# A change to a kernel

A Trainium2 kernel in raw Bass. Each change is traced through the code before it is run; then its result is given, and at the end why.

## The kernel

This version passes the check below. Parts that the changes do not touch are left out, as marked.

~~~python
from contextlib import ExitStack
import concourse.bass as bass
from concourse import mybir
F32 = mybir.dt.float32
F32R = mybir.dt.float32r
ALU = mybir.AluOpType
ACT = mybir.ActivationFunctionType
AX = mybir.AxisListType
P = 128
PI = 3.14159265358979
TWO_PI_A = 6.28125
TWO_PI_B = 2 * PI - TWO_PI_A
ROUND = 12582912.0
GONE = -3.0e38
LN_EPS = 1e-05
LRU_EPS = 1e-05
WEIGHT_EPS = 1e-20
ROUTED_SCALE = 2.5
TOP_GROUPS = 4
DVE_STEPS = ["stats", "mean_var", "xn", "choice", "pair_max", "quad_max", "quad_second", "group_max", "group_second",
             "group_score", "beats", "ties", "order", "rank", "group_mask", "masked", "masked_zero", "top8", "struck",
             "chosen", "chosen_sum", "sum_eps", "sum_inv", "weight", "weight_T"]
DRIVE_STEPS = ["in_im_sin", "in_im_cos", "in_re_cos", "in_re_sin", "scan_re", "scan_im"]
ACT_STEPS = ["x_T", "scores"]
NORM_STEPS = ["var_eps", "rstd"]
POOL_STEPS = ["skip", "turned_re", "turned_im", "re_cos", "im_sin", "h_re", "re_sin", "im_cos", "h_im"]
PE_STEPS = ["x_turn", "logits", "weight_turn"]
DRIVES = ["drive_im", "drive_re"]
POOL_SETUP = ["consts", "masks", "rates", "exponents", "powers", "one_e2", "one_e2_eps", "gamma"]
DVE_SETUP = ["gate_T", "angle", "turns", "whole_turns", "less_a", "less_b", "clamped", "size", "tables", "shared_lo", "lru_lo"]
ACT_SETUP = ["sin_cos", "shared_hi", "lru_hi"]
PE_SETUP = ["gate_turn", "shared_turn", "down_turn", "lru_turn"]
def after(eng, semaphore, steps, name, n=0):
    eng.wait_ge(semaphore, n * len(steps) + steps.index(name) + 1)
def build(nc, x, nu_log, theta_log, B_re, B_im, C_re, C_im, D_skip, gate_w, gate_bias,
          Wg, Wu, Wd, Sg, Su, Sd, out):
    BATCH, SEQ, D = x.shape
    E, I, _ = Wg.shape
    NG = 8
    PG = E // NG
    T = 512
    SUB = T // P
    NT = BATCH * SEQ // T
    NSEQ = T // SEQ
    R = P // E
    J = I // R
    SC = 2
    SH = Sg.shape[0] // SC
    U = J + SC
    LAG = 3
    HEAD = 5
    BUF = 2
    RING = 4
    LRU_AT = (36, 42)
    V = U + len(LRU_AT)
# ... lines 56 to 59 left out
    with ctx:
        def sb(name, shape, dt=F32):
            return ctx.enter_context(nc.sbuf_tensor(name, shape, dt))
        def pb(name):
            return ctx.enter_context(nc.psum_tensor(name, [P, 512], F32))
        def sem(name):
            return ctx.enter_context(nc.semaphore(name))
        with nc.sbuf_tensor("raw_wg", [P, J, D], F32) as raw_wg, nc.sbuf_tensor("raw_wu", [P, J, D], F32) as raw_wu, \
                nc.sbuf_tensor("raw_wd", [P, D, J], F32) as raw_wd:
# ... lines 69 to 86 left out
        before = sb("before", [P, NG, NG])
# ... lines 88 to 96 left out
        x_res = sb("x_res", [P, SUB, D])
        x_T = sb("x_T", [P, T])
        x_hi = sb("x_hi", [P, T], F32R)
        x_lo = sb("x_lo", [P, T], F32R)
        weight_T = sb("weight_T", [P, T])
        skip = sb("skip", [P, T])
        lru = sb("lru", [P, 4, T])
        small = sb("small", [P, 64])
        route = sb("route", [P, 7 * SUB * E])
        stats = small[:, 0:24].rearrange("p (s k) -> p s k", k=6)
        mv = small[:, 24:32].rearrange("p (s k) -> p s k", k=2)
        var_eps, rstd, w_sum, w_sum_eps, w_inv = (small[:, 32 + SUB * k:32 + SUB * (k + 1)] for k in range(5))
        h_parts = (lru[:, 0, :], lru[:, 2, :])
        y_T = lru[:, 0, :]
        (NU_LOG, THETA_LOG, DSKIP, NU, THETA, NEG_NU, DECAY, NEG_2NU, E2, ONE_E2, ONE_E2_EPS, GAMMA, BASE_E,
         HALF, HALF_PI) = range(15)
        def col(k):
            return cols[:, k:k + 1]
        def part(k):
            return route[:, k * SUB * E:(k + 1) * SUB * E]
        NSG = SUB * NG
        scores, choice = part(0), part(1)
        hi4, lo4 = (part(2)[:, k * NSG * 4:(k + 1) * NSG * 4].rearrange("p (g k) -> p g k", k=4) for k in range(2))
        hi2, mid2, low2, second2 = (part(3)[:, k * NSG * 2:(k + 1) * NSG * 2].rearrange("p (g k) -> p g k", k=2)
                                    for k in range(4))
        best, mid1, low1, second, score, rank, group_mask = (part(4)[:, k * NSG:(k + 1) * NSG] for k in range(7))
        top8 = part(4)[:, 7 * NSG:8 * NSG].rearrange("p (s k) -> p s k", k=8)
        beats, ties = (part(k).rearrange("p (g h) -> p g h", h=NG) for k in (5, 6))
        masked, masked_zero, struck, chosen = part(5), part(6), part(5), part(6)
        weight = route[:, 2 * SUB * E:4 * SUB * E].rearrange("p (s e r) -> p s e r", s=SUB, r=R)
        p_g = [pb(f"p_g{i}") for i in range(2)]
        p_u = [pb(f"p_u{i}") for i in range(2)]
        p_y = pb("p_y")
        p_a = pb("p_a")
        p_b = pb("p_b")
        p_c = pb("p_c")
        raw_lru = skip[:, :]
        x_res_flat = x_res[:, :, :].rearrange("p s d -> p (s d)")
        raw_gate = x_res_flat[0:E, 0:D]
        raw_sd = x_res_flat[:, D:D + SC * SH]
        raw_sg, raw_su = (lru[0:SH, k, SEQ:SEQ + SC * D].rearrange("p (c d) -> p c d", c=SC) for k in range(2))
        GROUP = 4
        groups = [(m, a) for a in range(0, J, GROUP) for m in range(2)]
        EARLY = 2
        turn_banks = [p_b, p_c]
        ROWS = 16
        pieces = range(0, D, ROWS)
        rates_in, gate_in, bias_in, lru_in, shared_in = (
            sem(s) for s in ("rates_in", "gate_in", "bias_in", "lru_in", "shared_in"))
        w_in = [sem(f"w_in{i}") for i in range(len(groups))]
        wd_in = [sem(f"wd_in{k}") for k in range(len(pieces))]
        x_loaded = sem("x_loaded")
        res_loaded = sem("res_loaded")
        stored = sem("stored")
        pool_setup, dve_setup, act_setup, pe_setup = (sem(f"{e}_setup") for e in ("pool", "dve", "act", "pe"))
        pool_step, dve_step, act_step, pe_step = (sem(f"{e}_step") for e in ("pool", "dve", "act", "pe"))
        pool_norm, pe_drive, dve_drive, x_hi_ready, x_lo_ready = (
            sem(s) for s in ("pool_norm", "pe_drive", "dve_drive", "x_hi_ready", "x_lo_ready"))
        w_turned, w_hi, w_lo = sem("w_turned"), sem("w_hi"), sem("w_lo")
        wd_hi, wd_lo = sem("wd_hi"), sem("wd_lo")
        g_ready, u_ready, silu_ready, up_ready, hid_ready, hi_ready, lo_ready, y_done = (
            sem(s) for s in ("g_ready", "u_ready", "silu_ready", "up_ready", "hid_ready", "hi_ready", "lo_ready",
                             "y_done"))
        y_moved, y_turned, out_ready = sem("y_moved"), sem("y_turned"), sem("out_ready")
        last_lo = sem("last_lo")
        def rows(j):
            return P if j >= SC else SH
        def half(n, h):
            return slice(h * n // 2, (h + 1) * n // 2)
        def place(j):
            return j + sum(j >= at for at in LRU_AT)
        lru_place = [at + r for r, at in enumerate(LRU_AT)]
        lru_behind = {at - 1: r for r, at in enumerate(LRU_AT)}
        def ring_free(eng, semaphore, n, q):
            if not first(n) or q >= RING:
                eng.wait_ge(semaphore, V * n + q - RING + 1)
        def first(n, tile=0):
            return isinstance(n, int) and n == tile
        def group_part(i, h):
            m, a = groups[i]
            return (wg, wu)[m][h][:, a * P:(a + GROUP) * P]
        def down_part(k, h):
            return wd[h][:, :].rearrange("p (j d) -> p d j", d=D)[:, pieces[k]:pieces[k] + ROWS, :]
        def raw_down(k):
            return raw_wd[:, pieces[k]:pieces[k] + ROWS, :]
        def turn_bank(i):
            return (p_g[1], p_u[1])[i] if i < EARLY else turn_banks[i % 2]
        turn_after = {j: i for j, i in enumerate(range(EARLY, 16))}
        turn_after.update({24 + 2 * k: i for k, i in enumerate(range(16, len(groups)))})
        block = ctx.enter_context(nc.Block())
        @block.sync
        def _(sp):
            sp.dma_start(x_in[:, :, :], x_tiles[0]).then_inc(x_loaded, 16)
            for k, v in ((NU_LOG, nu_log), (THETA_LOG, theta_log)):
                sp.dma_start(col(k), v.rearrange("(p o) -> p o", o=1)).then_inc(rates_in, 16)
            sp.dma_start(raw_gate, gate_w).then_inc(gate_in, 16)
            wide = [w.rearrange("e (r j) d -> (e r) j d", r=R) for w in (Wg, Wu)]
            def load_group(i):
                m, a = groups[i]
                sp.dma_start(raw_w[m][:, a:a + GROUP, :], wide[m][:, a:a + GROUP, :]).then_inc(w_in[i], 16)
            def load_down(k):
                d = pieces[k]
                for r in range(R):
                    sp.dma_start(raw_wd[r::R, d:d + ROWS, :],
                                 Wd[:, d:d + ROWS, r * J:(r + 1) * J]).then_inc(wd_in[k], 16)
            load_down(0)
            sp.dma_start(bias[:, :], gate_bias.partition_broadcast(P)).then_inc(bias_in, 16)
            load_group(0)
            load_group(1)
            load_down(1)
            for k, m in enumerate((B_re, B_im, C_re, C_im)):
                sp.dma_start(raw_lru[:, k * P:(k + 1) * P], m).then_inc(lru_in, 16)
            sp.dma_start(col(DSKIP), D_skip.rearrange("(p o) -> p o", o=1)).then_inc(lru_in, 16)
            load_down(2)
            sp.dma_start(raw_sg, Sg.rearrange("(c p) d -> p c d", c=SC)).then_inc(shared_in, 16)
            sp.dma_start(raw_su, Su.rearrange("(c p) d -> p c d", c=SC)).then_inc(shared_in, 16)
            sp.dma_start(raw_sd, Sd).then_inc(shared_in, 16)
            for k in range(3, len(pieces)):
                load_down(k)
            for i in range(EARLY, len(groups)):
                load_group(i)
            after(sp, pe_setup, PE_SETUP, "down_turn")
            sp.dma_start(x_res[:, :, :], x_tiles[0]).then_inc(res_loaded, 16)
            def store(n):
                sp.wait_ge(out_ready, n + 1)
                sp.dma_start(out_tiles[n], x_res[:, :, :]).then_inc(stored, 16)
            def load_x(n):
                after(sp, pe_step, PE_STEPS, "x_turn", n - 1)
                sp.dma_start(x_in[:, :, :], x_tiles[n]).then_inc(x_loaded, 16)
            def store_and_load_res(n):
                store(n)
                sp.wait_ge(stored, 16 * n + 16)
                sp.dma_start(x_res[:, :, :], x_tiles[n + 1]).then_inc(res_loaded, 16)
            load_x(1)
            with sp.Fori(0, NT - 2) as t:
                load_x(t + 2)
                store_and_load_res(t)
            store_and_load_res(NT - 2)
            for h in range(2):
                sp.wait_ge(out_ready, NT + h)
                sp.dma_start(out_tiles[NT - 1][:, half(SUB, h), :], x_res[:, half(SUB, h), :]).then_inc(stored, 16)
            sp.wait_ge(stored, 16 * (NT + 1))
        @block.gpsimd
        def _(pool):
            pool.memset(ident[:, :], 0.0)
            pool.memset(before[:, :, :], 1.0)
            pool.memset(minus_half[:, :], -0.5)
            pool.memset(eps[:, :], LN_EPS)
            pool.memset(col(BASE_E), 2.718281828459045)
            pool.memset(col(HALF), 0.5)
            pool.memset(col(HALF_PI), PI / 2)
            pool.iota(decay[:, :], [[1, SEQ]], base=0, channel_multiplier=0,
                      allow_small_or_imprecise_dtypes=True).then_inc(pool_setup, 1)
            after(pool, pool_setup, POOL_SETUP, "consts")
            pool.affine_select(out=ident[:, :], in_=ident[:, :], compare_op=ALU.not_equal, fill=1.0,
                               base=0, pattern=[[-1, P]], channel_multiplier=1)
            pool.affine_select(out=before[:, :, :], in_=before[:, :, :], compare_op=ALU.is_gt, fill=0.0,
                               base=0, pattern=[[1, NG], [-1, NG]], channel_multiplier=0).then_inc(pool_setup, 1)
            pool.wait_ge(rates_in, 32)
            pool.tensor_tensor(col(NU), col(BASE_E), col(NU_LOG), ALU.pow)
            pool.tensor_tensor(col(THETA), col(BASE_E), col(THETA_LOG), ALU.pow).then_inc(pool_setup, 1)
            def norm_scale(n):
                after(pool, dve_step, DVE_STEPS, "mean_var", n)
                pool.tensor_tensor(var_eps, mv[:, :, 1], eps[:, :], ALU.add).then_inc(pool_norm, 1)
                after(pool, pool_norm, NORM_STEPS, "var_eps", n)
                pool.tensor_tensor(rstd, var_eps, minus_half[:, :], ALU.pow).then_inc(pool_norm, 1)
# ... lines 263 to 275 left out
            def down_lo(k):
                pool.wait_ge(wd_hi, k + 1)
                pool.tensor_tensor(down_part(k, 1), raw_down(k),
                                   down_part(k, 0).bitcast(F32), ALU.subtract).then_inc(wd_lo, 1)
            def turned_re(n):
                after(pool, dve_drive, DRIVE_STEPS, "in_re_cos", n)
                pool.tensor_tensor(lru[:, 0, :], lru[:, 0, :], lru[:, 1, :], ALU.add).then_inc(pool_step, 1)
            def turned_im(n):
                after(pool, dve_drive, DRIVE_STEPS, "in_re_sin", n)
                pool.tensor_tensor(lru[:, 2, :], lru[:, 2, :], lru[:, 3, :], ALU.subtract).then_inc(pool_step, 1)
            def time(table):
                return table[:, :].unsqueeze(1).to_broadcast([P, NSEQ, SEQ])
            def by_time(a):
                return a.rearrange("p (s t) -> p s t", t=SEQ)
            def re_cos(n):
                after(pool, dve_drive, DRIVE_STEPS, "scan_re", n)
                pool.tensor_tensor(by_time(lru[:, 0, :]), by_time(lru[:, 1, :]), time(cos_t), ALU.mult).then_inc(pool_step, 1)
            def im_sin(n):
                after(pool, dve_drive, DRIVE_STEPS, "scan_im", n)
                pool.tensor_tensor(by_time(lru[:, 2, :]), by_time(lru[:, 3, :]), time(sin_t), ALU.mult).then_inc(pool_step, 1)
            def real_state(n):
                after(pool, pool_step, POOL_STEPS, "im_sin", n)
                pool.tensor_tensor(h_parts[0], lru[:, 0, :], lru[:, 2, :], ALU.subtract).then_inc(pool_step, 1)
            def re_sin(n):
                after(pool, pool_step, POOL_STEPS, "h_re", n)
                pool.tensor_tensor(by_time(lru[:, 2, :]), by_time(lru[:, 1, :]), time(sin_t), ALU.mult).then_inc(pool_step, 1)
            def im_cos(n):
                after(pool, pool_step, POOL_STEPS, "re_sin", n)
                pool.tensor_tensor(by_time(lru[:, 1, :]), by_time(lru[:, 3, :]), time(cos_t), ALU.mult).then_inc(pool_step, 1)
            def imaginary_state(n):
                after(pool, pool_step, POOL_STEPS, "im_cos", n)
                pool.tensor_tensor(h_parts[1], lru[:, 2, :], lru[:, 1, :], ALU.add).then_inc(pool_step, 1)
            def skipped(n):
                after(pool, act_step, ACT_STEPS, "x_T", n)
                if first(n):
                    after(pool, pe_setup, PE_SETUP, "lru_turn")
                    pool.wait_ge(lru_in, 16 * 5)
                else:
                    pool.wait_ge(y_moved, n)
                pool.tensor_tensor(skip[:, :], x_T[:, :], col(DSKIP).to_broadcast([P, T]), ALU.mult).then_inc(pool_step, 1)
            def lo(n, j):
                q, m = place(j), rows(j)
                if first(n, NT - 1) and j == U - 1:
                    return
                pool.wait_ge(hi_ready, V * n + q + 1)
                pool.tensor_tensor(hid_lo[0:m, q % RING, :], hid[0:m, q % RING, :],
# ... lines 322 to 330 left out
            def head(n):
                for j in range(HEAD):
                    lo(n, j)
                    if j == 2:
                        skipped(n)
            def rest(n, more):
                for j in range(HEAD, U):
                    lo(n, j)
                    if more and j == 8:
                        norm_scale(n + 1)
                    if j in recurrence:
                        recurrence[j](n)
            for k in range(len(pieces)):
                down_lo(k)
            pool.wait_ge(wd_lo, len(pieces))
            head(0)
            rest(0, True)
# ... lines 348 to 353 left out
        def _(act):
            act.preload_act_table(ACT.Sin)
            def sin_and_cos():
                after(act, dve_setup, DVE_SETUP, "size")
                act.activation(sin_t[:, :], lru[:, 2, 0:SEQ], ACT.Sin)
                act.activation(cos_t[:, :], lru[:, 3, 0:SEQ], ACT.Sin, scale=-1.0,
                               bias=col(HALF_PI)).then_inc(act_setup, 1)
            def lru_high():
                after(act, pe_setup, PE_SETUP, "lru_turn")
                act.copy(lru_w[0][:, 0:3 * P], p_a[:, 0:3 * P])
                act.activation(lru_w[0][:, 3 * P:4 * P], p_a[:, 3 * P:4 * P], ACT.Copy,
                               scale=-1.0).then_inc(act_setup, 1)
            def shared_high():
                after(act, pe_setup, PE_SETUP, "shared_turn")
                act.copy(sg[0][:, :], p_c[:, 0:SC * SH])
                act.copy(su[0][:, :], p_c[:, SC * SH:2 * SC * SH])
                after(act, pe_setup, PE_SETUP, "down_turn")
                act.copy(sd[0][:, :], p_y[0:SH, 0:SC * D]).then_inc(act_setup, 1)
            def x_transposed(n):
                after(act, pe_step, PE_STEPS, "x_turn", n)
                if not first(n):
                    after(act, pool_step, POOL_STEPS, "skip", n - 1)
                    act.wait_ge(x_lo_ready, n)
                act.copy(x_T[:, :], p_a[:, :]).then_inc(act_step, 1)
            def sigmoid(n):
                after(act, pe_step, PE_STEPS, "logits", n)
                if not first(n):
                    after(act, dve_step, DVE_STEPS, "chosen", n - 1)
                act.activation(scores, p_b[:, 0:SUB * E], ACT.Sigmoid).then_inc(act_step, 1)
            def x_high(n):
                after(act, act_step, ACT_STEPS, "x_T", n)
                if not first(n):
                    act.wait_ge(u_ready, U * n)
                act.copy(x_hi[:, :], x_T[:, :]).then_inc(x_hi_ready, 1)
            def silu(n, j):
                k, m = U * n + j, rows(j)
                act.wait_ge(g_ready, k + 1)
                act.activation(p_g[j % 2][0:m, :], p_g[j % 2][0:m, :], ACT.Silu).then_inc(silu_ready, 1)
            def hi(n, j):
                q, m = place(j), rows(j)
                act.wait_ge(hid_ready, U * n + j + 1)
                ring_free(act, y_done, n, q)
                act.copy(hid_hi[0:m, q % RING, :], hid[0:m, q % RING, :]).then_inc(hi_ready, 1)
                if j in lru_behind:
                    r = lru_behind[j]
                    q = lru_place[r]
                    after(act, pool_step, POOL_STEPS, ("h_re", "h_im")[r], n)
                    ring_free(act, y_done, n, q)
                    act.copy(hid_hi[:, q % RING, :], h_parts[r]).then_inc(hi_ready, 1)
            def group_hi(i):
                act.wait_ge(w_turned, i + 1)
                act.copy(group_part(i, 0), turn_bank(i)[:, :]).then_inc(w_hi, 1)
            def down_hi(k):
                act.wait_ge(wd_in[k], 16 * R)
                act.copy(down_part(k, 0), raw_down(k)).then_inc(wd_hi, 1)
            prepare = {14: x_transposed, 16: sigmoid}
            down_hi(0)
            x_transposed(0)
            x_high(0)
            sin_and_cos()
            sigmoid(0)
            down_hi(1)
            shared_high()
            group_hi(0)
            group_hi(1)
            down_hi(2)
            lru_high()
            act.preload_act_table(ACT.Silu)
            down_hi(3)
            silu(0, 0)
            down_hi(4)
            silu(0, 1)
            for k in range(5, len(pieces)):
                down_hi(k)
            for j in range(HEAD):
                if j >= 2:
                    silu(0, j)
                if j == 1:
                    act.wait_ge(wd_lo, (BUF + RING + 2) * T // (ROWS * J) + 1)
                if j == 3:
                    act.wait_ge(wd_lo, len(pieces))
                if j:
                    hi(0, j - 1)
                if j - 1 in turn_after:
                    group_hi(turn_after[j - 1])
            def rest(t, more):
                for j in range(HEAD, U):
                    silu(t, j)
                    if more and j == U - 1:
                        x_high(t + 1)
                    hi(t, j - 1)
                    if first(t) and j - 1 in turn_after:
                        group_hi(turn_after[j - 1])
                    if more and j in prepare:
                        prepare[j](t + 1)
            def head(t):
                silu(t + 1, 0)
                hi(t, U - 1)
                for j in range(1, HEAD):
                    silu(t + 1, j)
                    hi(t + 1, j - 1)
            rest(0, True)
            head(0)
            with act.Fori(1, NT - 1) as t:
                rest(t, True)
                head(t)
            rest(NT - 1, False)
            hi(NT - 1, U - 1)
        @block.vector
        def _(dve):
            setup_done = [0]
            def setup(ins):
                ins.then_inc(dve_setup, 1)
                setup_done[0] += 1
                dve.wait_ge(dve_setup, setup_done[0])
            def rotation():
                angle, turns, less = (lru[:, k, 0:SEQ] for k in range(3))
                size = lru[:, 3, 0:SEQ]
                after(dve, pool_setup, POOL_SETUP, "rates")
                setup(dve.tensor_scalar(angle, decay[:, :], col(THETA), None, ALU.mult))
                setup(dve.tensor_scalar(turns, angle, 1 / (2 * PI), ROUND, ALU.mult, ALU.add))
                setup(dve.tensor_scalar(turns, turns, ROUND, None, ALU.subtract))
                setup(dve.scalar_tensor_tensor(less, turns, -TWO_PI_A, angle, ALU.mult, ALU.add))
                setup(dve.scalar_tensor_tensor(less, turns, -TWO_PI_B, less, ALU.mult, ALU.add))
                setup(dve.tensor_scalar(less, less, 3.1415925, -3.1415925, ALU.min, ALU.max))
                setup(dve.scalar_tensor_tensor(size, less, -1.0, less, ALU.mult, ALU.max))
            def gate_in_place():
                after(dve, pe_setup, PE_SETUP, "gate_turn")
                setup(dve.tensor_copy(gate_T[:, :], p_c[:, 0:E]))
            def tables():
                after(dve, pool_setup, POOL_SETUP, "gamma")
                after(dve, act_setup, ACT_SETUP, "sin_cos")
                dve.tensor_scalar(gcos_t[:, :], cos_t[:, :], col(GAMMA), None, ALU.mult)
                dve.tensor_scalar(gsin_t[:, :], sin_t[:, :], col(GAMMA), None, ALU.mult)
                setup(dve.tensor_scalar(decay[:, :], decay[:, :], 0.0, col(DECAY), ALU.mult, ALU.add))
            def shared_low(n):
                after(dve, act_setup, ACT_SETUP, "shared_hi")
                dve.tensor_tensor(sg[1][:, :], p_c[:, 0:SC * SH], sg[0][:, :].bitcast(F32), ALU.subtract)
                dve.tensor_tensor(su[1][:, :], p_c[:, SC * SH:2 * SC * SH], su[0][:, :].bitcast(F32), ALU.subtract)
                dve.tensor_tensor(sd[1][:, :], p_y[0:SH, 0:SC * D], sd[0][:, :].bitcast(F32),
                                  ALU.subtract).then_inc(dve_setup, 1)
            def lru_low():
                after(dve, act_setup, ACT_SETUP, "lru_hi")
                hi_part, lo_part = lru_w
                dve.tensor_tensor(lo_part[:, 0:3 * P], p_a[:, 0:3 * P], hi_part[:, 0:3 * P].bitcast(F32), ALU.subtract)
                dve.scalar_tensor_tensor(lo_part[:, 3 * P:4 * P], p_a[:, 3 * P:4 * P], -1.0,
                                         hi_part[:, 3 * P:4 * P].bitcast(F32), ALU.mult,
                                         ALU.subtract).then_inc(dve_setup, 1)
            def group_lo(i):
                dve.wait_ge(w_hi, i + 1)
                dve.tensor_tensor(group_part(i, 1), turn_bank(i)[:, :], group_part(i, 0).bitcast(F32),
                                  ALU.subtract).then_inc(w_lo, 1)
            def time(table):
                return table[:, :].unsqueeze(1).to_broadcast([P, NSEQ, SEQ])
            def by_time(a):
                return a.rearrange("p (s t) -> p s t", t=SEQ)
            def done(name, n):
                after(dve, dve_step, DVE_STEPS, name, n)
            def norm_stats(n):
                dve.wait_ge(x_loaded, 16 * n + 16)
                for s in range(SUB):
                    last = dve.bn_stats(stats[:, s, :], x_in[:, s, :])
                last.then_inc(dve_step, 1)
            def norm_aggregate(n):
                for s in range(SUB):
                    last = dve.bn_aggr(mv[:, s, :], stats[:, s, :])
                last.then_inc(dve_step, 1)
            def normalise(n):
                after(dve, pool_norm, NORM_STEPS, "rstd", n)
                for s in range(SUB):
                    last = dve.tensor_scalar(x_in[:, s, :], x_in[:, s, :], mv[:, s, 0:1], rstd[:, s:s + 1],
                                             ALU.subtract, ALU.mult)
                last.then_inc(dve_step, 1)
            def in_re_cos(n):
                after(dve, pe_drive, DRIVES, "drive_re", n)
                dve.tensor_tensor(by_time(lru[:, 0, :]), by_time(p_a[:, :]), time(gcos_t), ALU.mult).then_inc(dve_drive, 1)
            def in_im_sin(n):
                after(dve, pe_drive, DRIVES, "drive_im", n)
                dve.tensor_tensor(by_time(lru[:, 1, :]), by_time(p_c[:, :]), time(gsin_t), ALU.mult).then_inc(dve_drive, 1)
            def in_im_cos(n):
                dve.tensor_tensor(by_time(lru[:, 2, :]), by_time(p_c[:, :]), time(gcos_t), ALU.mult).then_inc(dve_drive, 1)
            def in_re_sin(n):
                dve.tensor_tensor(by_time(lru[:, 3, :]), by_time(p_a[:, :]), time(gsin_t), ALU.mult).then_inc(dve_drive, 1)
            def scan_re(n):
                after(dve, pool_step, POOL_STEPS, "turned_re", n)
                scan(0)
            def scan_im(n):
                after(dve, pool_step, POOL_STEPS, "turned_im", n)
                scan(2)
            def scan(k):
                for s in range(NSEQ):
                    at = slice(s * SEQ, (s + 1) * SEQ)
                    last = dve.tensor_tensor_scan(lru[:, k + 1, at], decay[:, :], lru[:, k, at], 0.0,
                                                  ALU.mult, ALU.add)
                last.then_inc(dve_drive, 1)
            def choice_scores(n):
                after(dve, act_step, ACT_STEPS, "scores", n)
                if first(n):
                    dve.wait_ge(bias_in, 16)
                dve.tensor_tensor(choice.rearrange("p (s e) -> p s e", e=E),
                                  scores.rearrange("p (s e) -> p s e", e=E),
                                  bias[:, :].unsqueeze(1).to_broadcast([P, SUB, E]), ALU.add).then_inc(dve_step, 1)
            def pair_max(n):
                c = choice.rearrange("p (g k) -> p g k", k=PG)
                dve.tensor_tensor(hi4, c[:, :, 0:4], c[:, :, 4:8], ALU.max)
                dve.tensor_tensor(lo4, c[:, :, 0:4], c[:, :, 4:8], ALU.min).then_inc(dve_step, 1)
            def quad_max(n):
                dve.tensor_tensor(hi2, hi4[:, :, 0:2], hi4[:, :, 2:4], ALU.max)
                dve.tensor_tensor(mid2, hi4[:, :, 0:2], hi4[:, :, 2:4], ALU.min)
                dve.tensor_tensor(low2, lo4[:, :, 0:2], lo4[:, :, 2:4], ALU.max).then_inc(dve_step, 1)
            def quad_second(n):
                dve.tensor_tensor(second2, mid2, low2, ALU.max).then_inc(dve_step, 1)
            def group_max(n):
                dve.tensor_tensor(best, hi2[:, :, 0], hi2[:, :, 1], ALU.max)
                dve.tensor_tensor(mid1, hi2[:, :, 0], hi2[:, :, 1], ALU.min)
                dve.tensor_tensor(low1, second2[:, :, 0], second2[:, :, 1], ALU.max).then_inc(dve_step, 1)
            def group_second(n):
                dve.tensor_tensor(second, mid1, low1, ALU.max).then_inc(dve_step, 1)
            def group_score(n):
                dve.tensor_tensor(score, best, second, ALU.add).then_inc(dve_step, 1)
            def group_beats(n):
                other = score.rearrange("p (s g) -> p s g", g=NG).unsqueeze(2).to_broadcast([P, SUB, NG, NG])
                own = score.rearrange("p (s g) -> p s g", g=NG).unsqueeze(3).to_broadcast([P, SUB, NG, NG])
                b4, t4 = (a.rearrange("p (s g) h -> p s g h", s=SUB) for a in (beats, ties))
                dve.tensor_tensor(b4, other, own, ALU.is_gt)
                dve.tensor_tensor(t4, other, own, ALU.is_equal).then_inc(dve_step, 1)
            def group_ties(n):
                t3 = ties.rearrange("p (s g) h -> p s (g h)", s=SUB)
                prior = before[:, :, :].rearrange("p g h -> p (g h)").unsqueeze(1).to_broadcast([P, SUB, NG * NG])
                dve.tensor_tensor(t3, t3, prior, ALU.mult).then_inc(dve_step, 1)
            def group_order(n):
                t3 = ties.rearrange("p (s g) h -> p s (g h)", s=SUB)
                b3 = beats.rearrange("p (s g) h -> p s (g h)", s=SUB)
                dve.tensor_tensor(b3, b3, t3, ALU.add).then_inc(dve_step, 1)
            def group_rank(n):
                dve.tensor_reduce(rank, beats, AX.X, ALU.add).then_inc(dve_step, 1)
            def top_groups(n):
                dve.tensor_scalar(group_mask, rank, float(TOP_GROUPS), None, ALU.is_lt).then_inc(dve_step, 1)
            def mask(n):
                dve.tensor_tensor(masked.rearrange("p (g k) -> p g k", k=PG),
                                  choice.rearrange("p (g k) -> p g k", k=PG),
                                  group_mask.unsqueeze(2).to_broadcast([P, NSG, PG]), ALU.mult).then_inc(dve_step, 1)
            def mask_zero(n):
                dve.tensor_scalar(masked_zero, masked, 0.0, None, ALU.add).then_inc(dve_step, 1)
            def choose(n):
                for s in range(SUB):
                    last = dve.max(top8[:, s, :], masked_zero[:, s * E:(s + 1) * E])
                last.then_inc(dve_step, 1)
            def strike(n):
                for s in range(SUB):
                    last = dve.match_replace(struck[:, s * E:(s + 1) * E], top8[:, s, :],
                                             masked_zero[:, s * E:(s + 1) * E], GONE)
                last.then_inc(dve_step, 1)
            def chosen_scores(n):
                dve.scalar_tensor_tensor(chosen, struck, GONE / 2, scores, ALU.is_lt, ALU.mult).then_inc(dve_step, 1)
            def chosen_sum(n):
                dve.tensor_reduce(w_sum, chosen.rearrange("p (s e) -> p s e", e=E), AX.X, ALU.add).then_inc(dve_step, 1)
            def sum_eps(n):
                dve.tensor_scalar(w_sum_eps, w_sum, WEIGHT_EPS, None, ALU.add).then_inc(dve_step, 1)
            def sum_inv(n):
                dve.reciprocal(w_inv, w_sum_eps).then_inc(dve_step, 1)
            def weights(n):
                if not first(n):
                    after(dve, pe_step, PE_STEPS, "weight_turn", n - 1)
                for s in range(SUB):
                    last = dve.tensor_scalar(weight[:, s, :, :],
                                             chosen[:, s * E:(s + 1) * E].unsqueeze(2).to_broadcast([P, E, R]),
                                             w_inv[:, s:s + 1], ROUTED_SCALE, ALU.mult, ALU.mult)
                last.then_inc(dve_step, 1)
            def weight_in(n):
                after(dve, pe_step, PE_STEPS, "weight_turn", n)
                dve.tensor_copy(weight_T[:, :], p_b[:, :]).then_inc(dve_step, 1)
            def x_low(n):
                dve.wait_ge(x_hi_ready, n + 1)
                dve.tensor_tensor(x_lo[:, :], x_T[:, :], x_hi[:, :].bitcast(F32), ALU.subtract).then_inc(x_lo_ready, 1)
            def y_out(n):
                dve.wait_ge(y_done, V * n + V)
                after(dve, pool_step, POOL_STEPS, "skip", n)
                dve.tensor_tensor(y_T, p_y[:, :], skip[:, :], ALU.add).then_inc(y_moved, 1)
            def add_x(n):
                dve.wait_ge(y_turned, n + 1)
                dve.wait_ge(res_loaded, 16 * n + 16)
                dve.tensor_tensor(x_res[:, :, :], p_c[:, :].rearrange("p (s d) -> p s d", s=SUB), x_res[:, :, :],
                                  ALU.add).then_inc(out_ready, 1)
            between = {6: "stats", 7: "mean_var", 11: "xn", 22: "choice", 23: "pair_max", 24: "quad_max",
# ... lines 639 to 643 left out
            routing = {"stats": norm_stats, "mean_var": norm_aggregate, "xn": normalise, "choice": choice_scores,
# ... lines 645 to 648 left out
                       "struck": strike, "chosen": chosen_scores, "chosen_sum": chosen_sum, "sum_eps": sum_eps,
                       "sum_inv": sum_inv, "weight": weights, "weight_T": weight_in}
            def unit(n, j, more=False):
                k, m = U * n + j, rows(j)
                dve.wait_ge(u_ready, k + 1)
                up = up_w[0:m, j % BUF, :]
                if j >= SC:
                    ins = dve.tensor_tensor(up, p_u[j % 2][0:m, :], weight_T[0:m, :], ALU.mult)
                else:
                    ins = dve.tensor_copy(up, p_u[j % 2][0:m, :])
                ins.then_inc(up_ready, 1)
                if more and j - 1 in behind:
                    done(behind[j - 1], n + 1)
                step = between.get(j) if more else None
                if step == "x_lo":
                    x_low(n + 1)
                elif step:
                    routing[step](n + 1)
                if j in recurrence:
                    recurrence[j](n)
                if j == 0 and not first(n):
                    weight_in(n)
                dve.wait_ge(up_ready, k + 1)
                dve.wait_ge(silu_ready, k + 1)
                ring_free(dve, lo_ready, n, place(j))
                dve.tensor_tensor(hid[0:m, place(j) % RING, :], p_g[j % 2][0:m, :], up_w[0:m, j % BUF, :],
                                  ALU.mult).then_inc(hid_ready, 1)
                if step in routing:
                    done(step, n + 1)
                if j == 0 and not first(n):
                    done("weight_T", n)
                if more and j in behind:
                    routing[behind[j]](n + 1)
            def steps(*names, meanwhile=()):
                for name in names:
                    routing[name](0)
                    if name == names[-1]:
                        for f, *args in meanwhile:
                            f(*args)
                    done(name, 0)
            steps("stats", "mean_var", "xn")
            gate_in_place()
            rotation()
            tables()
            steps("choice", "pair_max", "quad_max", meanwhile=[(x_low, 0)])
            steps("quad_second", "group_max", meanwhile=[(shared_low, 0)])
            steps("group_second", meanwhile=[(group_lo, 0)])
            steps("group_score", "beats", meanwhile=[(group_lo, 1)])
            steps("ties", "order", "rank", "group_mask", "masked", "masked_zero", "top8", "struck")
            dve.wait_ge(wd_lo, (BUF + 1) * T // (ROWS * J) + 1)
            unit(0, 0)
            steps("chosen", "chosen_sum", "sum_eps", "sum_inv", "weight", meanwhile=[(unit, 0, 1)])
            steps("weight_T")
            for j in range(HEAD):
                if j == 2:
                    dve.wait_ge(wd_lo, (BUF + RING) * T // (ROWS * J) + 1)
                if j >= 2:
                    unit(0, j)
                if j == 0:
                    lru_low()
                if j - 1 in turn_after:
                    group_lo(turn_after[j - 1])
            def rest(t, more):
                for j in range(HEAD, U):
                    unit(t, j, more)
                    if first(t) and j - 1 in turn_after:
                        group_lo(turn_after[j - 1])
            def head(t):
                for j in range(HEAD):
                    unit(t + 1, j)
                    if j == 1:
                        y_out(t)
                    if j == 4:
                        add_x(t)
            rest(0, True)
            head(0)
            with dve.Fori(1, NT - 1) as t:
                rest(t, True)
                head(t)
            rest(NT - 1, False)
            q = place(U - 1) % RING
            dve.wait_ge(hi_ready, V * NT)
            dve.tensor_tensor(hid_lo[:, q, :], hid[:, q, :], hid_hi[:, q, :].bitcast(F32),
                              ALU.subtract).then_inc(last_lo, 1)
            dve.wait_ge(y_done, V * NT)
            after(dve, pool_step, POOL_STEPS, "skip", NT - 1)
            for h in range(2):
                dve.tensor_tensor(y_T[:, half(T, h)], p_y[:, half(T, h)], skip[:, half(T, h)],
                                  ALU.add).then_inc(y_moved, 1)
            dve.wait_ge(res_loaded, 16 * NT)
            for h in range(2):
                dve.wait_ge(y_turned, NT + h)
                dve.tensor_tensor(x_res[:, half(SUB, h), :],
                                  (p_c, p_a)[h][:, 0:T // 2].rearrange("p (s d) -> p s d", s=SUB // 2),
                                  x_res[:, half(SUB, h), :], ALU.add).then_inc(out_ready, 1)
        @block.tensor
        def _(pe):
            after(pe, pool_setup, POOL_SETUP, "masks")
            pe.wait_ge(gate_in, 16)
            pe.transpose(p_c[:, 0:E], raw_gate, ident[0:E, 0:E]).then_inc(pe_setup, 1)
            def lru_turn():
                pe.wait_ge(lru_in, 16 * 5)
                for k in range(4):
                    last = pe.transpose(p_a[:, k * P:(k + 1) * P], raw_lru[:, k * P:(k + 1) * P], ident[:, :])
                last.then_inc(pe_setup, 1)
            def shared_turn():
                pe.wait_ge(shared_in, 16 * 3)
                for k, raw in enumerate((raw_sg, raw_su)):
                    for c in range(SC):
                        at = (k * SC + c) * SH
                        last = pe.transpose(p_c[:, at:at + SH], raw[:, c, :], ident[0:SH, 0:SH])
                last.then_inc(pe_setup, 1)
                for c in range(SC):
                    last = pe.transpose(p_y[0:SH, c * D:(c + 1) * D], raw_sd[:, c * SH:(c + 1) * SH], ident[:, :])
                last.then_inc(pe_setup, 1)
            def group_turn(i):
                m, a = groups[i]
                pe.wait_ge(w_in[i], 16)
                if i >= EARLY:
                    if i < EARLY + 2:
                        if turn_bank(i) is p_b:
                            after(pe, dve_step, DVE_STEPS, "weight_T", 0)
                        else:
                            after(pe, dve_setup, DVE_SETUP, "shared_lo")
                    else:
                        pe.wait_ge(w_lo, i - 1)
                    if i >= 16:
                        after(pe, act_step, ACT_STEPS, "scores", 1)
                        after(pe, dve_drive, DRIVE_STEPS, "in_im_cos", 0)
                for c in range(GROUP):
                    last = pe.transpose(turn_bank(i)[:, c * P:(c + 1) * P],
                                        raw_w[m][:, a + c, :], ident[:, :])
                last.then_inc(w_turned, 1)
            def x_turn(n):
                after(pe, dve_step, DVE_STEPS, "xn", n)
                if first(n, 1):
                    after(pe, dve_setup, DVE_SETUP, "lru_lo")
                elif not first(n):
                    after(pe, dve_drive, DRIVE_STEPS, "in_re_sin", n - 2)
                for s in range(SUB):
                    last = pe.transpose(p_a[:, s * P:(s + 1) * P], x_in[:, s, :], ident[:, :])
                last.then_inc(pe_step, 1)
            def logits(n):
                after(pe, act_step, ACT_STEPS, "x_T", n)
                if first(n):
                    after(pe, dve_setup, DVE_SETUP, "gate_T")
                elif first(n, 1):
                    pe.wait_ge(w_lo, 16)
                else:
                    after(pe, dve_step, DVE_STEPS, "weight_T", n - 1)
                for s in range(SUB):
                    last = pe.matmul(p_b[:, s * E:(s + 1) * E], x_T[:, s * P:(s + 1) * P], gate_T[:, :],
                                     start=True, stop=True)
                last.then_inc(pe_step, 1)
            def drive(n, k, bank):
                b_hi, b_lo = (w[:, k * P:(k + 1) * P] for w in lru_w)
                pe.matmul(bank[:, :], b_lo, x_hi[:, :], start=True, stop=False)
                pe.matmul(bank[:, :], b_hi, x_hi[:, :], start=False, stop=False)
                pe.matmul(bank[:, :], b_hi, x_lo[:, :], start=False, stop=True).then_inc(pe_drive, 1)
            def drive_im(n):
                if first(n):
                    pe.wait_ge(w_lo, 16)
                else:
                    pe.wait_ge(out_ready, n)
                drive(n, 1, p_c)
            def drive_re(n):
                after(pe, act_step, ACT_STEPS, "x_T", n if first(n, NT - 1) else n + 1)
                drive(n, 0, p_a)
            def weight_turn(n):
                after(pe, dve_step, DVE_STEPS, "weight", n)
                if first(n, 1):
                    pe.wait_ge(w_lo, len(groups))
                for s in range(SUB):
                    last = pe.transpose(p_b[:, s * P:(s + 1) * P],
                                        weight[:, s, :, :].rearrange("p e r -> p (e r)"), ident[:, :])
                last.then_inc(pe_step, 1)
            def up(n, j):
                k, m = U * n + j, rows(j)
                if j == 0:
                    pe.wait_ge(x_hi_ready, n + 1)
                if first(n) and j == 0:
                    after(pe, dve_setup, DVE_SETUP, "shared_lo")
                if first(n) and j == 1:
                    pe.wait_ge(w_lo, EARLY)
                if first(n) and j >= SC and (j - SC) % GROUP == 0:
                    pe.wait_ge(w_lo, 2 * ((j - SC) // GROUP + 1))
                for bank, (w, s), ready in ((p_g[j % 2], (wg, sg), g_ready), (p_u[j % 2], (wu, su), u_ready)):
                    if j >= SC:
                        w_hi_, w_lo_ = (a[:, (j - SC) * P:(j - SC + 1) * P] for a in w)
                    else:
                        w_hi_, w_lo_ = (a[:, j * SH:(j + 1) * SH] for a in s)
                    if not (first(n) and j < 2):
                        pe.wait_ge(hid_ready if ready is g_ready else up_ready, k - 1)
                    pe.matmul(bank[0:m, :], w_lo_, x_hi[:, :], start=True, stop=False)
                    pe.matmul(bank[0:m, :], w_hi_, x_hi[:, :], start=False, stop=False)
                    if j == 0 and ready is g_ready:
                        pe.wait_ge(x_lo_ready, n + 1)
                    pe.matmul(bank[0:m, :], w_hi_, x_lo[:, :], start=False, stop=True).then_inc(ready, 1)
            def down(n, j):
                q, m = place(j), rows(j)
                if j == 0 and first(n):
                    pe.wait_ge(wd_lo, len(pieces))
                if j == 0 and not first(n):
                    pe.wait_ge(y_moved, n)
                if j >= SC:
                    weights = [a[:, (j - SC) * D:(j - SC + 1) * D] for a in wd]
                else:
                    weights = [a[:, j * D:(j + 1) * D] for a in sd]
                join(n, q, m, weights)
                if j in lru_behind:
                    r = lru_behind[j]
                    join(n, lru_place[r], P, [a[:, (2 + r) * P:(3 + r) * P] for a in lru_w])
            def join(n, q, m, weights):
                w_hi_, w_lo_ = weights
                h_hi_, h_lo_ = hid_hi[0:m, q % RING, :], hid_lo[0:m, q % RING, :]
                if first(n, NT - 1) and q == V - 1:
                    pe.wait_ge(last_lo, 1)
                else:
                    pe.wait_ge(lo_ready, V * n + q + 1)
                pe.matmul(p_y[:, :], w_lo_, h_hi_, start=(q == 0), stop=False)
                pe.matmul(p_y[:, :], w_hi_, h_hi_, start=False, stop=False)
                pe.matmul(p_y[:, :], w_hi_, h_lo_, start=False, stop=(q == V - 1)).then_inc(y_done, 1)
            def y_turn(n):
                pe.wait_ge(y_moved, n + 1)
                for s in range(SUB):
                    last = pe.transpose(p_c[:, s * P:(s + 1) * P], y_T[:, s * P:(s + 1) * P], ident[:, :])
                last.then_inc(y_turned, 1)
            prepare = {13: x_turn, 15: logits, 43: weight_turn}
            recurrence = {16: drive_im, 17: drive_re}
            x_turn(0)
            logits(0)
            group_turn(0)
            group_turn(1)
            shared_turn()
            lru_turn()
            up(0, 0)
            up(0, 1)
            weight_turn(0)
            for j in range(HEAD):
                if j >= 2:
                    up(0, j)
                if j >= LAG:
                    down(0, j - LAG)
                if j in turn_after:
                    group_turn(turn_after[j])
            def rest(t, more):
                for j in range(HEAD, U):
                    up(t, j)
                    down(t, j - LAG)
                    if first(t) and j in turn_after:
                        group_turn(turn_after[j])
                    if more and j in prepare:
                        prepare[j](t + 1)
                    if j in recurrence:
                        recurrence[j](t)
                down(t, U - 3)
            def head(t):
                up(t + 1, 0)
                down(t, U - 2)
                up(t + 1, 1)
                down(t, U - 1)
                up(t + 1, 2)
                up(t + 1, 3)
                down(t + 1, 0)
                up(t + 1, 4)
                down(t + 1, 1)
                y_turn(t)
            rest(0, True)
            head(0)
            with pe.Fori(1, NT - 1) as t:
                rest(t, True)
                head(t)
            rest(NT - 1, False)
            down(NT - 1, U - 2)
            down(NT - 1, U - 1)
            for h in range(2):
                pe.wait_ge(y_moved, NT + h)
                for s in range(SUB // 2):
                    at = (h * SUB // 2 + s) * P
                    last = pe.transpose((p_c, p_a)[h][:, s * P:(s + 1) * P], y_T[:, at:at + P], ident[:, :])
                last.then_inc(y_turned, 1)
_INS = ['L0_attn_inputs', 'L0_attn_nu_log', 'L0_attn_theta_log', 'L0_attn_B_re', 'L0_attn_B_im', 'L0_attn_C_re',
        'L0_attn_C_im', 'L0_attn_D_skip', 'L0_ffn_gate_w', 'L0_ffn_gate_bias', 'L0_ffn_Wg', 'L0_ffn_Wu', 'L0_ffn_Wd',
        'L0_ffn_Sg', 'L0_ffn_Su', 'L0_ffn_Sd']
_OUTS = [((16, 256, 128), 'float32')]
def kernel(**inputs):
# ... lines 935 to 940 left out
    for name in _INS:
        a = _np.ascontiguousarray(inputs[name])
        arrays[f"in_{name}_dram"] = a
        args.append(nc.dram_tensor(f"in_{name}_dram", a.shape, _mybir.dt.from_np(a.dtype), kind="ExternalInput").ap())
    for i, (shape, dtype) in enumerate(_OUTS):
        dt = _mybir.dt.from_np(_np.dtype(dtype))
        args.append(nc.dram_tensor(f"out_{i}_dram", shape, dt, kind="ExternalOutput").ap())
    build(nc, *args)
    r = _run(nc, [arrays], core_ids=[0])
    return r.results[0]["out_0_dram"]
~~~

## The check

Each version is built for the chip and then run in the instruction-level simulator with its race detector on. The run must end, and the outputs must be finite and agree with the reference within bounds. A version can fail by a data race, a semaphore race, a deadlock, NaN or inf, wrong values, a read of memory that it has not written, or a refusal by the build. The simulator fills memory that was never written with NaN and refuses most reads of bytes that still belong to an earlier tile. The race detector takes semaphore waits and drains, with what follows from them, as order. Queue order serves between TensorE's matmuls and transposes, except in the row-tile case below; on another engine it does not order a compute instruction's write after an earlier compute instruction's read, whatever the distance. It also counts as data races, when nothing orders them, two engines on one PSUM bank and 32-partition quadrant, reads included; two matmuls from different row tiles of one tiling mode into one bank and quadrant; and two Pool instructions in which different Q7 cores both read or both write the same 16 partitions, the cores being counted from each operand's start partition. A wait on an engine's compute instruction covers its earlier compute instructions. Most reads of SBUF or PSUM bytes last written under another tensor's name are refused, padding included.

## Change 1, to the kernel above

~~~diff
--- before.py
+++ after.py
@@ -137,8 +137,9 @@
         raw_sg, raw_su = (lru[0:SH, k, SEQ:SEQ + SC * D].rearrange("p (c d) -> p c d", c=SC) for k in range(2))
         GROUP = 4
         groups = [(m, a) for a in range(0, J, GROUP) for m in range(2)]
-        EARLY = 2
-        turn_banks = [p_b, p_c]
+        EARLY = 3
+        turn_banks = [p_g[1], p_u[1]]
+        later_banks = [p_c, p_b]
         ROWS = 16
         pieces = range(0, D, ROWS)
         rates_in, gate_in, bias_in, lru_in, shared_in = (
@@ -180,9 +181,10 @@
         def raw_down(k):
             return raw_wd[:, pieces[k]:pieces[k] + ROWS, :]
         def turn_bank(i):
-            return (p_g[1], p_u[1])[i] if i < EARLY else turn_banks[i % 2]
-        turn_after = {j: i for j, i in enumerate(range(EARLY, 16))}
-        turn_after.update({24 + 2 * k: i for k, i in enumerate(range(16, len(groups)))})
+            return turn_banks[i] if i < 2 else later_banks[i % 2]
+        LATE = 15
+        turn_after = {3 + k: i for k, i in enumerate(range(EARLY, LATE))}
+        turn_after.update({24 + 2 * k: i for k, i in enumerate(range(LATE, len(groups)))})
         block = ctx.enter_context(nc.Block())
         @block.sync
         def _(sp):
@@ -213,7 +215,9 @@
             sp.dma_start(raw_sd, Sd).then_inc(shared_in, 16)
             for k in range(3, len(pieces)):
                 load_down(k)
-            for i in range(EARLY, len(groups)):
+                if k == 5:
+                    load_group(2)
+            for i in range(3, len(groups)):
                 load_group(i)
             after(sp, pe_setup, PE_SETUP, "down_turn")
             sp.dma_start(x_res[:, :, :], x_tiles[0]).then_inc(res_loaded, 16)
@@ -423,7 +427,9 @@
             silu(0, 0)
             down_hi(4)
             silu(0, 1)
-            for k in range(5, len(pieces)):
+            down_hi(5)
+            group_hi(2)
+            for k in range(6, len(pieces)):
                 down_hi(k)
             for j in range(HEAD):
                 if j >= 2:
@@ -699,6 +705,7 @@
             unit(0, 0)
             steps("chosen", "chosen_sum", "sum_eps", "sum_inv", "weight", meanwhile=[(unit, 0, 1)])
             steps("weight_T")
+            group_lo(2)
             for j in range(HEAD):
                 if j == 2:
                     dve.wait_ge(wd_lo, (BUF + RING) * T // (ROWS * J) + 1)
@@ -764,15 +771,14 @@
             def group_turn(i):
                 m, a = groups[i]
                 pe.wait_ge(w_in[i], 16)
-                if i >= EARLY:
-                    if i < EARLY + 2:
-                        if turn_bank(i) is p_b:
-                            after(pe, dve_step, DVE_STEPS, "weight_T", 0)
-                        else:
-                            after(pe, dve_setup, DVE_SETUP, "shared_lo")
+                if i >= 2:
+                    if i == 2:
+                        after(pe, dve_setup, DVE_SETUP, "shared_lo")
+                    elif i == 3:
+                        after(pe, dve_step, DVE_STEPS, "weight_T", 0)
                     else:
                         pe.wait_ge(w_lo, i - 1)
-                    if i >= 16:
+                    if i >= LATE:
                         after(pe, act_step, ACT_STEPS, "scores", 1)
                         after(pe, dve_drive, DRIVE_STEPS, "in_im_cos", 0)
                 for c in range(GROUP):
@@ -793,7 +799,7 @@
                 if first(n):
                     after(pe, dve_setup, DVE_SETUP, "gate_T")
                 elif first(n, 1):
-                    pe.wait_ge(w_lo, 16)
+                    pe.wait_ge(w_lo, LATE)
                 else:
                     after(pe, dve_step, DVE_STEPS, "weight_T", n - 1)
                 for s in range(SUB):
@@ -807,7 +813,7 @@
                 pe.matmul(bank[:, :], b_hi, x_lo[:, :], start=False, stop=True).then_inc(pe_drive, 1)
             def drive_im(n):
                 if first(n):
-                    pe.wait_ge(w_lo, 16)
+                    pe.wait_ge(w_lo, LATE)
                 else:
                     pe.wait_ge(out_ready, n)
                 drive(n, 1, p_c)
@@ -829,7 +835,7 @@
                 if first(n) and j == 0:
                     after(pe, dve_setup, DVE_SETUP, "shared_lo")
                 if first(n) and j == 1:
-                    pe.wait_ge(w_lo, EARLY)
+                    pe.wait_ge(w_lo, 2)
                 if first(n) and j >= SC and (j - SC) % GROUP == 0:
                     pe.wait_ge(w_lo, 2 * ((j - SC) // GROUP + 1))
                 for bank, (w, s), ready in ((p_g[j % 2], (wg, sg), g_ready), (p_u[j % 2], (wu, su), u_ready)):
@@ -883,9 +889,11 @@
             lru_turn()
             up(0, 0)
             up(0, 1)
+            group_turn(2)
+            up(0, 2)
             weight_turn(0)
             for j in range(HEAD):
-                if j >= 2:
+                if j >= 3:
                     up(0, j)
                 if j >= LAG:
                     down(0, j - LAG)
~~~

### Trace

1. Hunks in diff order.
 - `EARLY = 3`; `turn_banks` becomes `p_g[1], p_u[1]`; the new `later_banks` is `[p_c, p_b]`.
 - `turn_bank(i)`: groups 0 and 1 use `turn_banks`, later even groups p_c, odd groups p_b. `LATE = 15`; `turn_after` gets a new map.
 - SP: `load_group(2)` moves between `load_down(5)` and `load_down(6)`; the rest load from 3.
 - ACT: `group_hi(2)` after `down_hi(5)`. DVE: `group_lo(2)` after `weight_T`.
 - PE `group_turn`: new bank waits; the late waits start at i >= 15.
 - PE: `logits(1)` and `drive_im(0)` wait on w_lo 15 instead of 16; `up(0,1)` waits on the literal 2.
 - PE: `group_turn(2)` and `up(0, 2)` come before `weight_turn(0)`; the loop starts `up` at j = 3.

2. Sizes. `pair_max` slices 0:4 and 4:8, so PG = 8, E = 64 and R = 2. I is not printed. J = 48 fits the printed schedule (U = 50, V = 52, 24 groups) and is used as a working value. D = 128, so there are 8 pieces.

3. The map. `range(3, 15)` gives j = 3..14 for groups 3..14. Groups 15..23 fall at j = 24, 26, ..., 40. Groups 0, 1 and 2 are explicit. PE tests `j in turn_after`; ACT and DVE test `j - 1`, so group 3 is split at their j = 4 in the head loop, group 4 at j = 5 in `rest`, and group 23 at j = 41. Each group is handled once on each engine in ascending order, so w_turned, w_hi and w_lo still count groups.

4. Are weights ready before `up(0, j)`? It waits for `2 * ((j - SC) // GROUP + 1)`.
 - j = 2 needs 2, j = 6 needs 4 (group 3 turned at PE j = 3), j = 14 needs 8, j = 18 needs 10.
 - j = 26 needs 14, j = 30 needs 16 (group 15 turned at 24, split on DVE at 25).
 - j = 34 needs 18 (group 17 at 28), j = 38 needs 20 (group 19 at 32), j = 46 needs 24 (group 23 at 40, split at 41).
 Every wait asks for a group already turned earlier in PE's own stream.

5. Bank of group 2, p_c. Earlier contents were the gate turn, then the shared turns. The readers are DVE `gate_in_place`, ACT `shared_high` and DVE `shared_low`. `after(pe, dve_setup, DVE_SETUP, "shared_lo")` asks for 10: gate_T 1, the seven of `rotation` 8, tables 9, shared_lo 10. DVE waited for `shared_hi` before its subtraction, so both engines' reads are finished.
 ACT then waits w_turned >= 3 and DVE w_hi >= 3. Group 4, next on p_c, waits w_lo >= 3. Closed.

6. Bank of group 3, p_b. It held logits(0), read by `sigmoid(0)`, and then weight_turn(0), read by `weight_in(0)`. The wait for `weight_T` of tile 0 follows both. Group 5 waits w_lo >= 4; in general i waits i - 1, which covers group i - 2 of the same bank.

7. Could tile-1 work meet a group still in a bank? `logits(1)` at PE j = 15 writes p_b after w_lo >= 15, hence after group 13 has been read. `drive_im(0)` at j = 16 writes p_c after w_lo >= 15, hence after group 14. Changing 16 to 15 is necessary, because group 15 is turned only at j = 24; 16 would have been unreachable there.

8. Group 15 goes to p_b at j = 24 with `i >= LATE`: it waits for scores(1) (ACT at its j = 16, the last reader of logits(1)) and `in_im_cos` of tile 0. Group 16 goes to p_c at j = 26; `in_im_cos` follows `in_im_sin` in the same DVE stream, so both p_c readers have finished. Group 23 leaves p_b before `weight_turn(1)` at j = 43 through `pe.wait_ge(w_lo, len(groups))`. That wait also frees p_c before `y_turn(0)`.

9. The moved `up(0, 2)`. It writes p_g[0] and p_u[0], k = 2, with waits hid_ready >= 1 and up_ready >= 1, both met by `unit(0,0)`. That unit's multiply reads p_g[0] after silu(0,0), so ACT and DVE are off the banks. Its weights need w_lo >= 2. The g_ready and u_ready order 0, 1, 2, 3 is kept, since the loop now skips j = 2.

10. Deadlock around the move? PE `up(0,2)` needs `unit(0,0)`, which DVE issues before "chosen". It needs silu(0,0), which ACT issues after `down_hi(3)`, and wd_lo >= 3, which needs only `down_hi(0..2)` and Pool. None waits for weight_turn(0). Then weight_turn(0) waits for "weight", whose predecessors need nothing more from PE. `unit(0,1)` needs u_ready 2, already issued.

11. ACT's new block: `group_hi(2)` waits w_turned 3, which needs PE through `up(0,1)`, shared_lo and w_in[2]. `up(0,1)` needs w_lo >= 2, from DVE `group_lo(0)` and `(1)` during the routing steps. Those need only earlier ACT work. `down_hi(6)` and `(7)` are behind this, but their consumers (DVE wd_lo >= 5 at j = 2, ACT wd_lo at j = 1 and 3) come later. DVE `group_lo(2)` waits only w_hi 3. No cycle appears.

12. At PE j = 15, `logits(1)` waits for `group_lo(14)`. DVE issues it after `unit(0,15)`, whose u_ready comes from `up(0,15)`, already issued. ACT does `group_hi(14)` at its j = 15, after x_transposed(1) at 14; that waits for x_turn(1) at PE j = 13, which needs xn from DVE j = 11. The chain runs forward.

13. SBUF: `load_group(2)` has its own region and semaphore `w_in[2]`, 16 per load, waited by `group_turn(2)`. The allocation lines are left out, so any overlay of raw weights cannot be seen; the printed order load, turn, high, low per group is unchanged. The waits on wd_lo before `unit` and `hi` also remain. Operands are legal: ACT and DVE read PSUM, and PE writes it.

14. TensorE issue order with neighbours: per the Trainium skill's PSUM page, different engines on one bank and quadrant collide, reads included. Group 2's p_c has no other user while it is split; lru_turn uses p_a and the next weight turn uses p_b.

15. Forecast: nothing found breaks. The riskiest access is group 2's transpose into p_c, closed by the `shared_lo` wait and by w_lo >= 3 before group 4. The reordered `up(0, 2)` is closed by hid_ready and up_ready >= 1. The version is expected to pass.

Verdict before the run: it passes the check (chance of passing: 88 in 100).

### Result

The version passed the check.

## Why change 1 passed

A near version failed with a data race:

~~~text
PsumBankConflict: PSUM bank conflict (core 0): PE WRITE(p_c) and the earlier DVE READ(p_c) both use PSUM bank 7, partitions 0-31, and nothing orders them: the earlier instruction is DVE instruction #74 and engine PE is only synchronized with DVE instructions through #73.
Prior Instruction I-1859 : DVE TensorTensor wait:S[w_hi]>=3 out=[dt.float32r@wg_lo_set+512:[[5632, 128], [1, 512]]] in=[dt.float32@p_c_set:[[512, 128], [1, 512]], dt.float32@wg_hi_set+512:[[5632, 128], [1, 512]]] op=AluOpType.subtract  update:S[w_lo]++1
[cut]
~~~

From that version to this one:

~~~diff
--- before.py
+++ after.py
@@ -183,6 +183,7 @@
         def turn_bank(i):
             return turn_banks[i] if i < 2 else later_banks[i % 2]
-        turn_after = {j: i for j, i in enumerate(range(EARLY, 16))}
-        turn_after.update({24 + 2 * k: i for k, i in enumerate(range(16, len(groups)))})
+        LATE = 15
+        turn_after = {3 + k: i for k, i in enumerate(range(EARLY, LATE))}
+        turn_after.update({24 + 2 * k: i for k, i in enumerate(range(LATE, len(groups)))})
         block = ctx.enter_context(nc.Block())
         @block.sync
@@ -705,7 +706,7 @@
             steps("chosen", "chosen_sum", "sum_eps", "sum_inv", "weight", meanwhile=[(unit, 0, 1)])
             steps("weight_T")
+            group_lo(2)
             for j in range(HEAD):
                 if j == 2:
-                    group_lo(2)
                     dve.wait_ge(wd_lo, (BUF + RING) * T // (ROWS * J) + 1)
                 if j >= 2:
@@ -778,5 +779,5 @@
                     else:
                         pe.wait_ge(w_lo, i - 1)
-                    if i >= 16:
+                    if i >= LATE:
                         after(pe, act_step, ACT_STEPS, "scores", 1)
                         after(pe, dve_drive, DRIVE_STEPS, "in_im_cos", 0)
@@ -799,5 +800,5 @@
                     after(pe, dve_setup, DVE_SETUP, "gate_T")
                 elif first(n, 1):
-                    pe.wait_ge(w_lo, 16)
+                    pe.wait_ge(w_lo, LATE)
                 else:
                     after(pe, dve_step, DVE_STEPS, "weight_T", n - 1)
@@ -813,5 +814,5 @@
             def drive_im(n):
                 if first(n):
-                    pe.wait_ge(w_lo, 16)
+                    pe.wait_ge(w_lo, LATE)
                 else:
                     pe.wait_ge(out_ready, n)
~~~

The likeliest break is p_c between groups 2 and 4. `later_banks` puts both there, and group 4's own guard in `group_turn` is `pe.wait_ge(w_lo, i - 1)`, that is w_lo >= 3. This is a count: it means "group 2 has been read" only if group 2's increment is among DVE's first three.

Here `group_lo(2)` stands before DVE's head loop, and `turn_after = {3 + k: i ...}` brings group 3 to DVE's j = 4 and group 4 to j = 5. The third increment is therefore group 2's read. PE's `up(0, 4)`, ahead of group 4's turn, also waits for `unit(0, 2)`, which DVE issues after `group_lo(2)`.

In the near version `turn_after` sent group 3 to key 0, so DVE ran `group_lo(3)` at j = 1, ahead of `group_lo(2)` at j = 2. The third increment was then group 3's read of p_b, and PE could transpose group 4 into p_c while group 2 was still to be read. The message fits: the unordered read waits `S[w_hi]>=3` and writes `wg_lo_set+512`, which is group 2 (wg, a = 4). PE is ordered only through #73, likely `group_lo(3)`; the PE write is likely group 4's.

The deciding rule, one bank and quadrant never used by two engines unordered, is in the message and the Trainium skill's PSUM page. Moving only one of the two lines: not run.

On a chip. No chip run of this version is shown, and a pass in the simulator leaves that open.

The trace in hindsight. Steps 3, 5 and 6 decided it: ascending order per engine makes w_lo >= 3 cover group 2.

Step 2 is false: "J = 48", a guess over a left-out shape. The message's row of 5632 gives J = 44, so U = 46, V = 48 and 22 groups. Hence step 3's "Groups 15..23" at 24 to 40 is 15..21 at 24 to 36, and "group 23 at j = 41" is group 21 at 37. Step 4's "j = 46 needs 24" does not occur; j = 42 needs 22, with group 21 turned at 36. Step 8's "Group 23" is group 21.

Step 11 is false in naming "DVE wd_lo >= 5" as a consumer of pieces 6 and 7: it needs pieces 0 to 4. ACT's wait at j = 1 is not one either: it asks for wd_lo >= 6, pieces 0 to 5. Of the waits named there, only ACT's at j = 3 needs all 8.

Step 13's doubt about overlays is settled for the simulator.

To carry over. When a change moves one member of a series that shares a counting semaphore, list the increments in the producer's own issue order and check that the n-th one is still the access that the consumer's threshold stands for.
